# A change to a kernel

A Trainium2 kernel in Tile. Each change is traced through the code before it is run; then its result is given, and at the end why.

## The inputs

From the reference program:

~~~python
kernel_name = 'mk_seq_postln_d1_jaxref_r8_310f0e'
~~~

The reference program's inputs, by name, type and shape:

~~~text
L0_attn_x: float32 [16, 512, 128]
L0_attn_Wq: float32 [128, 128]
L0_attn_Wk: float32 [128, 128]
L0_attn_Wv: float32 [128, 128]
L0_attn_Wo: float32 [128, 128]
L0_attn_G1: float32 [128, 8]
L0_attn_G2: float32 [8, 128]
L0_attn_gamma: float32 [128]
L0_attn_beta: float32 [128]
L0_attn_theta: float32 [16, 1, 8]
L0_ffn_router_w: float32 [8, 128]
L0_ffn_rg: float32 [8, 128, 512]
L0_ffn_ru: float32 [8, 128, 512]
L0_ffn_rd: float32 [8, 512, 128]
L0_ffn_sg: float32 [128, 1024]
L0_ffn_su: float32 [128, 1024]
L0_ffn_sd: float32 [1024, 128]
~~~

## The kernel

This version passes the check below.

~~~python
import math
from contextlib import ExitStack
import concourse.bass as bass
import concourse.tile as tile
from concourse import mybir
from concourse.bass import ds, ts
from concourse.masks import make_identity
from concourse._compat import with_exitstack
F32 = mybir.dt.float32
I32 = mybir.dt.int32
AF = mybir.ActivationFunctionType
ALU = mybir.AluOpType
AX = mybir.AxisListType
PSUM = bass.MemoryType.PSUM
DRAM = bass.MemoryType.DRAM
ORDERED = {mybir.EngineType.PE, mybir.EngineType.Activation, mybir.EngineType.DVE, mybir.EngineType.Pool}
P = 128
B, N, D = 16, 512, 128
NC = N // P
T = B * N
NT = T // P
E, CAP, IR, IS = 8, 1280, 512, 1024
NS = CAP // P
NSLOT = E * CAP
LN_EPS = 1e-5
RMS_EPS = 2.0 ** -23
FLT_MIN = 2.0 ** -126
C1 = 6.28125
C2 = 2029.0 / 2 ** 20
C3 = 2.0 * math.pi - C1 - C2
MAGIC = 1.5 * 2.0 ** 23
PI_BELOW = 3.141592
@with_exitstack
def tile_kernel(
    ctx: ExitStack,
    tc: tile.TileContext,
    x: bass.AP,
    xt: bass.AP,
    wqkv: bass.AP,
    wo: bass.AP,
    g1t: bass.AP,
    g2: bass.AP,
    gamma: bass.AP,
    beta: bass.AP,
    theta: bass.AP,
    router_t: bass.AP,
    rg: bass.AP,
    ru: bass.AP,
    rd: bass.AP,
    sg: bass.AP,
    su: bass.AP,
    sd: bass.AP,
    out: bass.AP,
):
    nc = tc.nc
    outv = out.rearrange("(t p) d -> p t d", p=P)
    keep = ctx.enter_context(tc.tile_pool(name="keep", bufs=1))
    dram = ctx.enter_context(tc.tile_pool(name="dram", bufs=1, space=DRAM))
    small = ctx.enter_context(tc.tile_pool(name="small", bufs=4))
    hp = ctx.enter_context(tc.tile_pool(name="hid", bufs=3))
    sp = ctx.enter_context(tc.tile_pool(name="sil", bufs=2))
    xg_dram = dram.tile([NSLOT, D], F32, name="xg_dram")
    y_dram = dram.tile([NSLOT + P, D], F32, name="y_dram")
    ident = keep.tile([P, P], F32, name="ident")
    make_identity(nc, ident)
    neghalf = keep.tile([P, NT], F32, name="neghalf")
    nc.gpsimd.memset(neghalf, -0.5)
    x1 = keep.tile([P, NT, D], F32, name="x1")
    x1T = keep.tile([P, T], F32, name="x1T")
    base = x1T.rearrange("p (t d) -> p t d", d=D)
    rms = keep.tile([P, NT], F32, name="rms")
    logits = keep.tile([P, NT, E], F32, name="logits")
    wts = keep.tile([P, 2, NT], F32, name="wts")
    idx = keep.tile([P, 2, NT], I32, name="idx")
    sg_sb = keep.tile([P, IS], F32, name="sg_sb")
    su_sb = keep.tile([P, IS], F32, name="su_sb")
    sd_sb = keep.tile([P, IS // P, D], F32, name="sd_sb")
    def ln_stats(src, mv, n):
        st = small.tile([P, n, 6], F32, tag="st", name="st")
        for c in range(n):
            nc.vector.bn_stats(st[:, c, :], src[:, c, :])
        for c in range(n):
            nc.vector.bn_aggr(mv[:, c, :], st[:, c, :])
    def rstd_of(var, n, eps):
        ve = small.tile([P, n], F32, tag="ve", name="ve")
        nc.vector.tensor_scalar(ve, var, eps, None, ALU.add)
        r = small.tile([P, n], F32, tag="rstd", name="rstd")
        nc.gpsimd.tensor_tensor(r, ve, neghalf[:, :n], ALU.pow)
        return r
    def shared_steps(b):
        h = {}
        up, down = [], []
        seq = x1T[:, ts(b, N)]
        half = IS // P // 2
        def gate_half(i):
            if i % half == 0:
                h[i // half] = hp.tile([P, half, N], F32, tag="h", name=f"h_{b}_{i}")
            pool, tag = home["g"]
            pg = pool.tile([P, N], F32, tag=tag, name=f"pg_{b}_{i}")
            nc.tensor.matmul(pg, sg_sb[:, ts(i, P)], seq, start=True, stop=True)
            sl = sp.tile([P, N], F32, tag="sl", name=f"sl_{b}_{i}")
            nc.scalar.activation(sl, pg, AF.Silu)
            h["s", i] = sl
        def up_half(i):
            pool, tag = home["u"]
            pu = pool.tile([P, N], F32, tag=tag, name=f"pu_{b}_{i}")
            nc.tensor.matmul(pu, su_sb[:, ts(i, P)], seq, start=True, stop=True)
            nc.vector.tensor_tensor(h[i // half][:, i % half, :], h.pop(("s", i)), pu, ALU.mult)
        def down_half(c, k):
            if k == 0:
                pool, tag = home["d"]
                h["d"] = pool.tile([P, D], F32, tag=tag, name=f"pd_{b}_{c}")
            pd = h["d"]
            for i in range(k * half, k * half + half):
                nc.tensor.matmul(
                    pd, h[k][:, i - k * half, ts(c, P)], sd_sb[:, i, :], start=(i == 0), stop=(i == IS // P - 1)
                )
            if k == 1:
                t = b * NC + c
                nc.vector.tensor_tensor(base[:, t, :], pd, x1[:, t, :], ALU.add)
                done.add(t)
        for i in range(IS // P):
            up.append((b, UP_NS, lambda i=i: gate_half(i)))
            up.append((b, UP_NS, lambda i=i: up_half(i)))
        for c in range(NC):
            for k in range(2):
                down.append((b, DOWN_NS, lambda c=c, k=k: down_half(c, k)))
        return up, down
    home = {}
    done = set()
    UP_NS, DOWN_NS = 860, 440
    def shared_order(seqs):
        steps, behind = [], []
        for b in seqs:
            up, down = shared_steps(b)
            steps += up[:4] + behind + up[4:]
            behind = down
        return steps + behind
    feed = shared_order(range(B))
    groups = [(0, 4), (4, 8), (8, 11), (11, 13), (13, 15), (15, 16)]
    with ExitStack() as ph:
        cst = ph.enter_context(tc.tile_pool(name="cst", bufs=1))
        wk1 = ph.enter_context(tc.tile_pool(name="wk1", bufs=1))
        wk2 = ph.enter_context(tc.tile_pool(name="wk2", bufs=2))
        wk3 = ph.enter_context(tc.tile_pool(name="wk3", bufs=3))
        xp = ph.enter_context(tc.tile_pool(name="xp", bufs=4))
        etp = ph.enter_context(tc.tile_pool(name="etp", bufs=8))
        rp = ph.enter_context(tc.tile_pool(name="route", bufs=1))
        ps_e = ph.enter_context(tc.tile_pool(name="ps_e", bufs=4, space=PSUM))
        ps_w = ph.enter_context(tc.tile_pool(name="ps_w", bufs=4, space=PSUM))
        home.update(g=(ps_w, "w"), u=(ps_w, "w"), d=(ps_w, "w"))
        xs, xts = {}, {}
        def load_xT(b):
            xts[b] = xT = wk2.tile([P, N], F32, tag="xT", name=f"xT_{b}")
            nc.sync.dma_start(xT, xt[b])
        def load_x(b):
            xs[b] = x_sb = xp.tile([P, NC, D], F32, tag="x_sb", name=f"x_{b}")
            nc.sync.dma_start(x_sb, x[b].rearrange("(c p) d -> p c d", p=P))
        with tc.manual_schedule(engines=ORDERED):
            th_sb = cst.tile([P, D], F32, name="th_sb")
            nc.sync.dma_start(th_sb, theta.partition_broadcast(P))
            W = cst.tile([P, 4, D], F32, name="W")
            nc.scalar.dma_start(W[:, 0:3, :], wqkv.rearrange("p (a d) -> p a d", d=D))
            load_xT(0)
            g1t_sb = cst.tile([8, D], F32, name="g1t_sb")
            nc.scalar.dma_start(g1t_sb, g1t)
            g2_sb = cst.tile([8, D], F32, name="g2_sb")
            nc.scalar.dma_start(g2_sb, g2)
            half_pi = cst.tile([P, 1], F32, name="half_pi")
            nc.vector.memset(half_pi, math.pi / 2)
            warm = cst.tile([P, 1], F32, name="warm")
            nc.scalar.activation(warm, half_pi, AF.Silu)
            load_x(0)
            wo_sb = cst.tile([P, D], F32, name="wo_sb")
            rw_sb = cst.tile([P, 32], F32, name="rw_sb")
            nc.gpsimd.memset(rw_sb, 0.0)
            gam = cst.tile([P, D], F32, name="gam")
            bet = cst.tile([P, D], F32, name="bet")
            load_xT(1)
            load_x(1)
            nc.sync.dma_start(wo_sb, wo)
            nc.sync.dma_start(rw_sb[:, 0:E], router_t)
            nc.sync.dma_start(gam, gamma.partition_broadcast(P))
            nc.sync.dma_start(bet, beta.partition_broadcast(P))
            posi = cst.tile([P, NC], I32, name="posi")
            nc.gpsimd.iota(posi, pattern=[[P, NC]], base=0, channel_multiplier=1)
            pos = cst.tile([P, NC], F32, name="pos")
            nc.vector.tensor_copy(pos, posi)
            rowi = cst.tile([P, 1], I32, name="rowi")
            nc.gpsimd.iota(rowi, pattern=[[0, 1]], base=0, channel_multiplier=1)
            nc.vector.tensor_scalar(rowi, rowi, 16, None, ALU.bitwise_and)
            bitf = cst.tile([P, 1], F32, name="bitf")
            nc.vector.tensor_copy(bitf, rowi)
            par = cst.tile([P, 2], F32, name="par")
            nc.vector.tensor_scalar(par[:, 0:1], bitf, -1.0 / 16, 1.0, ALU.mult, ALU.add)
            nc.vector.tensor_scalar(par[:, 1:2], bitf, 1.0 / 16, None, ALU.mult)
            expi = cst.tile([P, E], I32, name="expi")
            nc.gpsimd.iota(expi, pattern=[[1, E]], base=0, channel_multiplier=0)
            expf = cst.tile([P, E], F32, name="expf")
            nc.vector.tensor_copy(expf, expi)
            first = cst.tile([P, E], F32, name="first")
            nc.vector.tensor_scalar(first, expf, -1.0, float(E), ALU.mult, ALU.add)
            startrow = cst.tile([P, E], F32, name="startrow")
            nc.vector.tensor_scalar(startrow, expf, float(CAP), float(-NSLOT), ALU.mult, ALU.add)
            count = cst.tile([P, E], F32, name="count")
            nc.vector.memset(count, 0.0)
            ones = cst.tile([P, P], F32, name="ones")
            nc.vector.memset(ones, 1.0)
            causal = cst.tile([P, P], F32, name="causal")
            nc.gpsimd.affine_select(
                causal, ones, pattern=[[1, P]], compare_op=ALU.is_ge, fill=0.0, base=0, channel_multiplier=-1
            )
            tri = cst.tile([P, P], F32, name="tri")
            nc.gpsimd.affine_select(
                tri, ones, pattern=[[1, P]], compare_op=ALU.is_gt, fill=0.0, base=0, channel_multiplier=-1
            )
            bmask = cst.tile([P, 64], F32, name="bmask")
            nc.gpsimd.memset(bmask, 1.0)
            nc.gpsimd.affine_select(
                bmask, bmask, pattern=[[-16, 8], [0, 8]], compare_op=ALU.is_ge, fill=0.0, base=0, channel_multiplier=1
            )
            nc.gpsimd.affine_select(
                bmask, bmask, pattern=[[16, 8], [0, 8]], compare_op=ALU.is_ge, fill=0.0, base=15, channel_multiplier=-1
            )
            NVP = 4
            vpads = []
            for i in range(NVP):
                vp = cst.tile([P, 4, 4, 40], F32, name=f"vpad{i}")
                nc.gpsimd.memset(vp, 0.0)
                vpads.append(vp)
            zer = cst.tile([P, D], F32, name="zer")
            nc.vector.memset(zer, 0.0)
            nc.sync.dma_start(y_dram[ds(NSLOT, P), :], zer)
            pg = ps_w.tile([P, D], F32, tag="w", name="pg12")
            nc.tensor.matmul(pg, g1t_sb, g2_sb, start=True, stop=True)
            cst_tok = cst.tile([P, NC, 2, 16, 2, 8], F32, name="cst_tok")
            ang = wk1.tile([P, NC, D], F32, tag="o", name="ang")
            turns_ = wk1.tile([P, NC, D], F32, tag="w", name="turns")
            for c0, c1 in ((0, 1), (1, NC)):
                a, k = ang[:, c0:c1, :], turns_[:, c0:c1, :]
                for c in range(c0, c1):
                    nc.vector.tensor_scalar(ang[:, c, :], th_sb, pos[:, c : c + 1], None, ALU.mult)
                nc.vector.tensor_scalar(k, a, 1.0 / (2.0 * math.pi), MAGIC, ALU.mult, ALU.add)
                nc.vector.tensor_scalar(k, k, MAGIC, None, ALU.subtract)
                for part in (C1, C2, C3):
                    nc.vector.scalar_tensor_tensor(a, k, -part, a, ALU.mult, ALU.add)
                nc.vector.tensor_scalar(a, a, -PI_BELOW, PI_BELOW, ALU.max, ALU.min)
                nc.vector.scalar_tensor_tensor(k, a, -1.0, a, ALU.mult, ALU.max)
                for c in range(c0, c1):
                    for s, (from_, scale, bias) in enumerate([(turns_, -1.0, half_pi), (ang, 1.0, 0.0)]):
                        nc.scalar.activation(
                            cst_tok[:, c, 0, :, s, :], from_[:, c, :].rearrange("p (h d) -> p h d", d=8), AF.Sin,
                            scale=scale, bias=bias,
                        )
                if c0 == 0:
                    nc.vector.tensor_copy(W[:, 3, :], pg)
            for c0, c1 in ((0, 1), (1, NC)):
                nc.vector.tensor_copy(
                    cst_tok[:, c0:c1, 1].rearrange("p c h s d -> p c (h s d)"),
                    cst_tok[:, c0:c1, 0].rearrange("p c h s d -> p c (h s d)"),
                )
            nc.vector.tensor_scalar(wo_sb, wo_sb, 0.5, None, ALU.mult)
        hats, qkt, ets, states, gates, oTs = {}, {}, {}, {}, {}, {}
        def project(t):
            b, c = divmod(t, NC)
            pq = ps_w.tile([P, 4, D], F32, tag="w", name=f"pq_{t}")
            nc.tensor.matmul(
                pq.rearrange("p a d -> p (a d)"), xts[b][:, ts(c, P)], W.rearrange("p a d -> p (a d)"),
                start=True, stop=True,
            )
            qk = wk2.tile([P, 2 * D], F32, tag="qk", name=f"qk_{t}")
            nc.scalar.activation(qk, pq[:, 0:2, :].rearrange("p a d -> p (a d)"), AF.Silu)
            if c == 0:
                gates[b] = wk2.tile([P, NC, D], F32, tag="gate", name=f"gate_{b}")
            nc.scalar.activation(gates[b][:, c, :], pq[:, 3, :], AF.Tanh, scale=0.5)
            nc.scalar.copy(
                vpads[t % NVP][:, :, :, 0:8], pq[:, 2, :].rearrange("p (a b d) -> p a b d", a=4, b=4)
            )
            hats[t] = hat = wk2.tile([P, 2, 2 * D], F32, tag="hat", name=f"hat_{t}")
            nc.vector.tensor_tensor(
                hat.rearrange("p a (h s d) -> p (a h) s d", s=2, d=8),
                qk.rearrange("p (h d) -> p h d", d=8).unsqueeze(2).to_broadcast([P, 32, 2, 8]),
                cst_tok[:, c].rearrange("p a h s d -> p (a h) s d"),
                ALU.mult,
            )
        def turn_over(t):
            hat = hats[t]
            pt = ps_w.tile([P, 2, 2, P], F32, tag="w", name=f"pt_{t}")
            for a in range(2):
                for s in range(2):
                    nc.tensor.transpose(pt[:, a, s, :], hat[:, a, ts(s, P)], ident)
            kT = wk2.tile([P, 2, P], F32, tag="kT", name=f"kT_{t}")
            nc.scalar.copy(kT, pt[:, 1])
            q2 = wk2.tile([P, 2, 2, P], F32, tag="q2", name=f"q2_{t}")
            for j in range(2):
                nc.scalar.activation(q2[:, :, j, :], pt[:, 0], AF.Copy, scale=par[:, j : j + 1])
            qT = wk3.tile([P, 2, P], F32, tag="qT", name=f"qT_{t}")
            nc.scalar.copy(qT, pt[:, 0])
            qkt[t] = (kT, q2, qT)
        def remember(t):
            b, c = divmod(t, NC)
            hat = hats.pop(t)
            if c + 1 == NC:
                return
            vp = vpads[t % NVP]
            pst = ps_w.tile([P, 2, 64], F32, tag="w", name=f"pst_{t}")
            for s in range(2):
                for i in range(4):
                    nc.tensor.matmul(
                        pst[32 * i : 32 * i + 32, s, :], hat[:, 1, ds(s * P + 32 * i, 32)],
                        vp[:, 2 * s : 2 * s + 2, :, 0:8], start=True, stop=True,
                    )
            states[t] = new = wk3.tile([P, 2, 64], F32, tag="state", name=f"state_{t}")
            mask = bmask.unsqueeze(1).to_broadcast([P, 2, 64])
            if c == 0:
                nc.vector.tensor_tensor(new, pst, mask, ALU.mult)
            else:
                add = wk2.tile([P, 2, 64], F32, tag="add", name=f"add_{t}")
                nc.vector.tensor_tensor(add, pst, mask, ALU.mult)
                nc.gpsimd.tensor_tensor(new, states[t - 1], add, ALU.add)
        def energies(t):
            kT, q2, _ = qkt[t]
            pes = [ps_e.tile([P, 4, P], F32, tag="e", name=f"pe_{t}_{g}") for g in range(4)]
            for s in range(2):
                for g in range(4):
                    rows = slice(32 * g, 32 * g + 32)
                    nc.tensor.matmul(
                        pes[g][:, 2 * s : 2 * s + 2, :], kT[rows, s, :], q2[rows, s, :, :], start=True, stop=True
                    )
            ets[t] = []
            for g in range(4):
                et = etp.tile([P, 4, P], F32, tag="et", name=f"et_{t}_{g}")
                nc.vector.tensor_tensor(et, pes[g], causal.unsqueeze(1).to_broadcast([P, 4, P]), ALU.mult)
                ets[t].append(et)
        def values(t):
            b, c = divmod(t, NC)
            et, vpf = ets.pop(t), vpads[t % NVP].rearrange("p a b d -> p (a b d)")
            _, _, qT = qkt.pop(t)
            pout = ps_w.tile([P, P], F32, tag="w", name=f"pout_{t}")
            if c > 0:
                state = states.pop(t - 1) if c == NC - 1 else states[t - 1]
                for a in (0, 2, 1, 3):
                    s = a // 2
                    nc.tensor.matmul(
                        pout[32 * a : 32 * a + 32, :], state[:, s, ts(a % 2, 32)], qT[:, s, :],
                        start=True, stop=False,
                    )
            for gg in range(2):
                for j in range(2):
                    for a in (0, 2, 1, 3):
                        s, g = a // 2, 2 * (a % 2) + gg
                        at = a * 160 + 32 * (2 * gg + j)
                        nc.tensor.matmul(
                            pout[32 * a : 32 * a + 32, :], vpf[:, at : at + 32], et[g][:, 2 * s + j, :],
                            start=(c == 0 and gg == 0 and j == 0), stop=(gg == 1 and j == 1),
                        )
            if c == 0:
                oTs[b] = wk2.tile([P, N], F32, tag="oT", name=f"oT_{b}")
            nc.scalar.copy(oTs[b][:, ts(c, P)], pout)
        def after(b):
            mine = slice(b * NC, b * NC + NC)
            oT, gate, x_sb = oTs.pop(b), gates.pop(b), xs.pop(b)
            po = ps_w.tile([P, NC, D], F32, tag="w", name=f"po_{b}")
            for c in range(NC):
                nc.tensor.matmul(po[:, c, :], oT[:, ts(c, P)], wo_sb, start=True, stop=True)
            nc.gpsimd.tensor_tensor(x_sb, x_sb, bet.unsqueeze(1).to_broadcast([P, NC, D]), ALU.add)
            yield
            o = wk1.tile([P, NC, D], F32, tag="o", name=f"o_{b}")
            nc.vector.scalar_tensor_tensor(o, gate, 1.0, po, ALU.add, ALU.mult)
            yield
            mv = small.tile([P, NC, 2], F32, tag="mv", name="mv")
            ln_stats(o, mv, NC)
            r = rstd_of(mv[:, :, 1], NC, LN_EPS)
            yield
            w = wk1.tile([P, NC, D], F32, tag="w", name=f"w_{b}")
            for c in range(NC):
                nc.vector.scalar_tensor_tensor(
                    w[:, c, :], o[:, c, :], mv[:, c, 0:1], gam, ALU.subtract, ALU.mult
                )
            yield
            for c in range(NC):
                nc.vector.scalar_tensor_tensor(
                    w[:, c, :], w[:, c, :], r[:, c : c + 1], x_sb[:, c, :], ALU.mult, ALU.add
                )
            yield
            mv2 = small.tile([P, NC, 2], F32, tag="mv2", name="mv2")
            ln_stats(w, mv2, NC)
            r2 = rstd_of(mv2[:, :, 1], NC, LN_EPS)
            yield
            yield
            nb = small.tile([P, NC], F32, tag="nb", name="nb")
            nc.vector.scalar_tensor_tensor(nb, mv2[:, :, 0], -1.0, r2, ALU.mult, ALU.mult)
            for c in range(NC):
                nc.scalar.activation(
                    x1[:, b * NC + c, :], w[:, c, :], AF.Identity, bias=nb[:, c : c + 1], scale=r2[:, c : c + 1]
                )
            sq = small.tile([P, NC], F32, tag="sq", name="sq")
            nc.vector.tensor_tensor(sq, r2, r2, ALU.mult)
            nc.vector.tensor_tensor(sq, sq, mv2[:, :, 1], ALU.mult)
            nc.vector.tensor_scalar(sq, sq, RMS_EPS, None, ALU.add)
            nc.gpsimd.tensor_tensor(rms[:, mine], sq, neghalf[:, :NC], ALU.pow)
            yield
            px1 = ps_w.tile([P, N], F32, tag="w", name=f"px1_{b}")
            for c in range(NC):
                nc.tensor.transpose(px1[:, ts(c, P)], x1[:, b * NC + c, :], ident)
            nc.scalar.copy(x1T[:, ts(b, N)], px1)
            yield "narrow"
            plg = ps_w.tile([P, P], F32, tag="w", name=f"plg_{b}")
            for c in range(NC):
                nc.tensor.matmul(
                    plg[32 * c : 32 * c + 32, :], rw_sb, x1T[:, ds(b * N + c * P, P)], start=True, stop=True
                )
            lg = wk1.tile([P, P], F32, tag="lg", name=f"lg_{b}")
            nc.scalar.copy(lg, plg)
            yield
            plt = ps_w.tile([P, NC, 32], F32, tag="w", name=f"plt_{b}")
            nc.tensor.transpose(plt.rearrange("p c e -> p (c e)"), lg, ident)
            nc.vector.tensor_copy(logits[:, mine, :], plt[:, :, 0:E])
        def route(b0, b1):
            t0, n = b0 * NC, (b1 - b0) * NC
            mine = slice(t0, t0 + n)
            def wide(name):
                return rp.tile([P, n, E], F32, tag=name, name=f"{name}_{b0}")
            def narrow(name):
                return rp.tile([P, n], F32, tag=name, name=f"{name}_{b0}")
            def by_token(t):
                return t.unsqueeze(2).to_broadcast([P, n, E])
            def by_expert(t):
                return t.unsqueeze(1).to_broadcast([P, n, E])
            prob = wide("prob")
            nc.vector.tensor_tensor(prob, logits[:, mine, :], by_token(rms[:, mine]), ALU.mult)
            yield
            top = narrow("top")
            nc.vector.tensor_reduce(top, prob, AX.X, ALU.max)
            yield
            nc.vector.tensor_tensor(prob, prob, by_token(top), ALU.subtract)
            yield "exp"
            nc.scalar.activation(prob, prob, AF.Exp)
            yield "wait"
            tot = narrow("tot")
            nc.vector.tensor_reduce(tot, prob, AX.X, ALU.add)
            yield
            nc.vector.reciprocal(tot, tot)
            yield
            nc.vector.tensor_tensor(prob, prob, by_token(tot), ALU.mult)
            yield
            nc.vector.scalar_tensor_tensor(prob, prob, FLT_MIN, prob, ALU.is_ge, ALU.mult)
            yield
            hots, tops = [], []
            tmp = wide("tmp")
            for k in range(2):
                m = narrow(f"m{k}")
                nc.vector.tensor_reduce(m, prob, AX.X, ALU.max)
                yield
                nc.vector.tensor_tensor(tmp, prob, by_token(m), ALU.is_equal)
                yield
                nc.vector.tensor_tensor(tmp, tmp, by_expert(first), ALU.mult)
                yield
                f = narrow(f"f{k}")
                nc.vector.tensor_reduce(f, tmp, AX.X, ALU.max)
                yield
                hot = wide(f"hot{k}")
                nc.vector.tensor_tensor(hot, tmp, by_token(f), ALU.is_equal)
                yield
                if k == 0:
                    nc.vector.scalar_tensor_tensor(prob, hot, -4.0, prob, ALU.mult, ALU.add)
                    yield
                hots.append(hot)
                tops.append(m)
            sel = wide("sel")
            nc.vector.tensor_tensor(sel, hots[0], hots[1], ALU.add)
            yield "wait"
            self_ = sel.rearrange("p t e -> p (t e)")
            pin = ps_w.tile([P, 2, n, E], F32, tag="w", name=f"pin_{b0}")
            nc.tensor.matmul(pin[:, 0].rearrange("p t e -> p (t e)"), tri, self_, start=True, stop=True)
            nc.tensor.matmul(pin[:, 1].rearrange("p t e -> p (t e)"), ones, self_, start=True, stop=True)
            inside = rp.tile([P, 2, n, E], F32, tag="inside", name=f"inside_{b0}")
            nc.scalar.copy(inside, pin)
            both = narrow("both")
            nc.vector.tensor_tensor(both, tops[0], tops[1], ALU.add)
            yield
            nc.vector.reciprocal(both, both)
            yield
            for k in range(2):
                nc.vector.tensor_tensor(wts[:, k, mine], tops[k], both, ALU.mult)
                yield
            sums = [rp.tile([P, n + 1, E], F32, tag=f"sum{i}", name=f"sum{i}_{b0}") for i in range(2)]
            nc.vector.tensor_copy(sums[0][:, 0, :], count)
            yield
            nc.vector.tensor_copy(sums[0][:, 1:, :], inside[:, 1])
            yield
            step, a = 1, 0
            while step <= n:
                s0, s1 = sums[a], sums[1 - a]
                nc.vector.tensor_tensor(s1[:, step:, :], s0[:, step:, :], s0[:, : n + 1 - step, :], ALU.add)
                nc.vector.tensor_copy(s1[:, :step, :], s0[:, :step, :])
                yield
                step, a = 2 * step, 1 - a
            nc.vector.tensor_copy(count, sums[a][:, n, :])
            rank = sums[a][:, :n, :]
            nc.vector.tensor_tensor(rank, rank, inside[:, 0], ALU.add)
            yield
            nc.vector.tensor_scalar(tmp, rank, float(CAP), None, ALU.is_lt)
            yield
            nc.vector.tensor_tensor(rank, rank, by_expert(startrow), ALU.add)
            yield
            nc.vector.tensor_tensor(rank, rank, tmp, ALU.mult)
            yield
            for k in range(2):
                nc.vector.tensor_tensor(tmp, rank, hots[k], ALU.mult)
                yield
                f = narrow(f"slot{k}")
                nc.vector.tensor_reduce(f, tmp, AX.X, ALU.add)
                yield
                nc.vector.tensor_scalar(idx[:, k, mine], f, float(NSLOT), None, ALU.add)
                scatters.extend((k, t) for t in range(t0, t0 + n))
                yield
        def scatter(k, t):
            i = nc.gpsimd.indirect_dma_start(
                out=xg_dram[:, :],
                out_offset=bass.IndirectOffsetOnAxis(ap=idx[:, k, t : t + 1], axis=0),
                in_=x1[:, t, :],
                in_offset=None,
                bounds_check=NSLOT - 1,
                oob_is_err=False,
            )
            tc.declare_no_dep(i.ins, group="scatter", reason="rows of different slots")
            tc.add_to_no_dep_group("scatter", i.ins)
        scatters = []
        ready = {}
        turns, todo, told = [], [], {}
        def advance(gens, slot=None):
            for g in list(gens):
                if told.get(id(g)) == slot:
                    told[id(g)] = next(g, gens)
                    if told[id(g)] is gens:
                        gens.remove(g)
                        del told[id(g)]
        def shared(t, n=1):
            ns = 0
            for _ in range(n):
                if feed and ready.get(feed[0][0], 10 ** 9) <= t:
                    _, took, f = feed.pop(0)
                    f()
                    ns += took
            return ns
        def sprinkle(t, n, slot=None):
            for _ in range(n):
                if not todo or t < todo[0][0]:
                    return
                g = todo[0][1]
                if told.get(id(g)) not in (None, slot):
                    return
                r = told[id(g)] = next(g, todo)
                if r is todo:
                    todo.pop(0)
                    del told[id(g)]
                if r is not None:
                    return
        def stopped(*what):
            if todo and told.get(id(todo[0][1])) in what:
                told[id(todo[0][1])] = None
                return True
            return False
        with tc.manual_schedule(engines=ORDERED):
            for t in range(-2, NT + 1):
                coming, here, left = 0 <= t + 2 < NT, 0 <= t < NT, 0 <= t - 1 < NT
                stopped("wait")
                if coming:
                    if (t + 2) % NC == 0 and 2 <= (t + 2) // NC + 1 < B:
                        load_xT((t + 2) // NC + 1)
                        load_x((t + 2) // NC + 1)
                    project(t + 2)
                if t == 2:
                    nc.sync.dma_start(sg_sb, sg)
                    nc.sync.dma_start(su_sb, su)
                    nc.sync.dma_start(sd_sb, sd.rearrange("(c p) d -> p c d", p=P))
                shared(t)
                sprinkle(t, 2)
                if 0 <= t + 1 < NT:
                    turn_over(t + 1)
                shared(t)
                advance(turns)
                if here:
                    energies(t)
                if stopped("exp"):
                    sprinkle(t, 1)
                if left:
                    values(t - 1)
                if 0 <= t + 1 < NT:
                    remember(t + 1)
                advance(turns, "narrow")
                advance(turns)
                sprinkle(t, 3)
                for _ in range(3):
                    if scatters:
                        scatter(*scatters.pop(0))
                if left and (t - 1) % NC == NC - 1:
                    b = (t - 1) // NC
                    turns.append(after(b))
                    ready[b] = t + 6
                    for b0, b1 in groups:
                        if b == b1 - 1:
                            todo.append([t + 7, route(b0, b1)])
            begun, sent, t, over = 0, 0, NT + 1, 12
            while turns or todo or scatters or over:
                if not (turns or todo or scatters):
                    over -= 1
                begun += shared(t) or UP_NS
                stopped("wait")
                if stopped("exp"):
                    sprinkle(t, 1)
                if t % 2 == 0:
                    advance(turns, "narrow")
                    advance(turns)
                if not turns and todo:
                    todo[0][0] = t
                sprinkle(t, 4)
                if scatters and begun >= sent:
                    scatter(*scatters.pop(0))
                    sent = max(sent, begun - 1300) + 1300
                t += 1
    with ExitStack() as ph:
        wp = ph.enter_context(tc.tile_pool(name="wexp", bufs=2))
        ep = ph.enter_context(tc.tile_pool(name="eio", bufs=2))
        esp = ph.enter_context(tc.tile_pool(name="esil", bufs=3))
        gp = ph.enter_context(tc.tile_pool(name="gath", bufs=12))
        fp = ph.enter_context(tc.tile_pool(name="fin", bufs=3))
        ps_g = ph.enter_context(tc.tile_pool(name="ps_g", bufs=3, space=PSUM))
        ps_d = ph.enter_context(tc.tile_pool(name="ps_d", bufs=2, space=PSUM))
        parts = [(0, 512), (512, 512), (1024, 256)]
        def rows_of(e):
            rg_sb = wp.tile([P, IR], F32, tag="rg", name=f"rg_{e}")
            nc.sync.dma_start(rg_sb, rg[e])
            ru_sb = wp.tile([P, IR], F32, tag="ru", name=f"ru_{e}")
            nc.sync.dma_start(ru_sb, ru[e])
            rd_sb = wp.tile([P, IR // P, D], F32, tag="rd", name=f"rd_{e}")
            nc.sync.dma_start(rd_sb, rd[e].rearrange("(c p) d -> p c d", p=P))
            xg = wp.tile([P, NS, D], F32, tag="xg", name=f"xg_{e}")
            nc.sync.dma_start(xg, xg_dram[ts(e, CAP), :].rearrange("(c p) d -> p c d", p=P))
            xgT = ep.tile([P, CAP], F32, tag="xgT", name=f"xgT_{e}")
            for o0, n in parts:
                pt = ps_d.tile([P, N], F32, tag="d", name=f"ept_{e}_{o0}")
                for c in range(n // P):
                    nc.tensor.transpose(pt[:, ts(c, P)], xg[:, o0 // P + c, :], ident)
                nc.vector.tensor_copy(xgT[:, ds(o0, n)], pt[:, :n])
            return rg_sb, ru_sb, rd_sb, xgT
        ready = rows_of(0)
        for e in range(E):
            rg_sb, ru_sb, rd_sb, xgT = ready
            y = ep.tile([P, NS, D], F32, tag="y", name=f"y_{e}")
            for o0, n in parts:
                h = ep.tile([P, IR // P, N], F32, tag="eh", name=f"eh_{e}_{o0}")
                for i in range(IR // P):
                    pg = ps_g.tile([P, N], F32, tag="g", name=f"peg_{e}_{o0}_{i}")
                    nc.tensor.matmul(pg[:, :n], rg_sb[:, ts(i, P)], xgT[:, ds(o0, n)], start=True, stop=True)
                    pu = ps_g.tile([P, N], F32, tag="u", name=f"peu_{e}_{o0}_{i}")
                    nc.tensor.matmul(pu[:, :n], ru_sb[:, ts(i, P)], xgT[:, ds(o0, n)], start=True, stop=True)
                    sl = esp.tile([P, N], F32, tag="sl", name=f"esl_{e}_{o0}_{i}")
                    nc.scalar.activation(sl[:, :n], pg[:, :n], AF.Silu)
                    nc.vector.tensor_tensor(h[:, i, :n], sl[:, :n], pu[:, :n], ALU.mult)
                if o0 == parts[-1][0] and e + 1 < E:
                    ready = rows_of(e + 1)
                pd = ps_d.tile([P, NC, D], F32, tag="d", name=f"ped_{e}_{o0}")
                for c in range(n // P):
                    for i in range(IR // P):
                        nc.tensor.matmul(
                            pd[:, c, :], h[:, i, ts(c, P)], rd_sb[:, i, :],
                            start=(i == 0), stop=(i == IR // P - 1),
                        )
                nc.scalar.copy(y[:, o0 // P : (o0 + n) // P, :], pd[:, : n // P, :])
            nc.scalar.dma_start(y_dram[ts(e, CAP), :].rearrange("(c p) d -> p c d", p=P), y)
        pairs, stats, outs = {}, {}, {}
        def gather(t):
            pairs[t] = ys = gp.tile([P, 2, D], F32, tag="y", name=f"y_{t}")
            for k in range(2):
                nc.gpsimd.indirect_dma_start(
                    out=ys[:, k, :],
                    out_offset=None,
                    in_=y_dram[:, :],
                    in_offset=bass.IndirectOffsetOnAxis(ap=idx[:, k, t : t + 1], axis=0),
                    bounds_check=NSLOT,
                    oob_is_err=False,
                )
        def add_up(t):
            ys = pairs.pop(t)
            for k in range(2):
                nc.vector.scalar_tensor_tensor(
                    base[:, t, :], ys[:, k, :], wts[:, k, t : t + 1], base[:, t, :], ALU.mult, ALU.add
                )
            lot = lot_of[t]
            if t == lot[0]:
                stats[lot] = small.tile([P, NC, 2], F32, tag="mv", name="mv")
            ln_stats(base[:, t : t + 1, :], stats[lot][:, t - lot[0] : t - lot[0] + 1, :], 1)
        def root(lot):
            n = lot[1] - lot[0]
            outs[lot] = rstd_of(stats[lot][:, :n, 1], n, LN_EPS)
        def put_out(lot):
            n = lot[1] - lot[0]
            mv, rs = stats.pop(lot), outs.pop(lot)
            nb = small.tile([P, n], F32, tag="nb", name="nb")
            nc.vector.scalar_tensor_tensor(nb, mv[:, :n, 0], -1.0, rs, ALU.mult, ALU.mult)
            res = fp.tile([P, n, D], F32, tag="res", name=f"res_{lot[0]}")
            for c in range(n):
                nc.scalar.activation(
                    res[:, c, :], base[:, lot[0] + c, :], AF.Identity, bias=nb[:, c : c + 1], scale=rs[:, c : c + 1]
                )
                if c == n - 1:
                    nc.sync.dma_start(outv[:, lot[0] : lot[1], :], res)
                yield
        lots = [(b * NC, b * NC + NC) for b in range(B - 1)] + [(t, t + 1) for t in range(NT - NC, NT)]
        lot_of = {t: lot for lot in lots for t in range(*lot)}
        home.update(g=(ps_g, "g"), u=(ps_g, "u"), d=(ps_d, "d"))
        with tc.manual_schedule(engines=ORDERED):
            now, PER, LAG = 0, 2700, 14000
            due, leaving, at = [], [], {}
            g, a = 0, 0
            while feed or a < NT or due or leaving:
                if feed:
                    _, took, f = feed.pop(0)
                    f()
                    now += took
                else:
                    now += 1500
                if g < NT and now >= PER * g:
                    gather(g)
                    at[g] = now
                    g += 1
                if a < g and now >= at[a] + LAG and a in done:
                    add_up(a)
                    lot = lot_of[a]
                    if a == lot[1] - 1:
                        wait = 2500 if feed else 0
                        due.append((now + wait, lambda lot=lot: root(lot)))
                        due.append((now + 3 * wait, lambda lot=lot: leaving.append(put_out(lot))))
                    a += 1
                while due and min(due, key=lambda d: d[0])[0] <= now:
                    d = min(due, key=lambda d: d[0])
                    due.remove(d)
                    d[1]()
                for _ in range(1 if feed else NC):
                    if leaving and next(leaving[0], due) is due:
                        leaving.pop(0)
def kernel(**inputs):
    import numpy as _np
    import concourse.bacc as _bacc
    import concourse.tile as _tile
    from concourse import mybir as _mybir
    from concourse.bass_utils import run_bass_kernel_spmd as _run
    a = {k.removeprefix("L0_").removeprefix("attn_").removeprefix("ffn_"): _np.asarray(v) for k, v in inputs.items()}
    arrays = {
        "x": a["x"],
        "xt": a["x"].transpose(0, 2, 1),
        "wqkv": _np.concatenate([a["Wq"], a["Wk"], a["Wv"]], axis=1),
        "wo": a["Wo"],
        "g1t": a["G1"].T,
        "g2": a["G2"],
        "gamma": a["gamma"],
        "beta": a["beta"],
        "theta": a["theta"].reshape(128),
        "router_t": a["router_w"].T,
        "rg": a["rg"],
        "ru": a["ru"],
        "rd": a["rd"],
        "sg": a["sg"],
        "su": a["su"],
        "sd": a["sd"],
    }
    arrays = {k: _np.ascontiguousarray(v) for k, v in arrays.items()}
    nc = _bacc.Bacc("TRN2", target_bir_lowering=False, num_devices=1)
    args = [
        nc.dram_tensor(k, v.shape, _mybir.dt.from_np(v.dtype), kind="ExternalInput").ap()
        for k, v in arrays.items()
    ]
    o = nc.dram_tensor("o", (T, D), _mybir.dt.float32, kind="ExternalOutput").ap()
    with _tile.TileContext(nc) as tc:
        tile_kernel(tc, *args, o)
    r = _run(nc, [arrays], core_ids=[0])
    return r.results[0]["o"].reshape(B, N, D)
~~~

## The check

Each version is built for the chip and then run in the instruction-level simulator with its race detector on. The run must end, and the outputs must be finite and agree with the reference within bounds. A version can fail by a data race, a semaphore race, a deadlock, NaN or inf, wrong values, a read of memory that it has not written, or a refusal by the build. The simulator fills memory that was never written with NaN and refuses most reads of bytes that still belong to an earlier tile. Tile gives a tile its slot at its first write; tiles of one tag take their slots in the order in which the code first writes them, while other ready work may be reordered; a deadlock over slots is found when the kernel is built.

## Change 1, to the kernel above

~~~diff
--- before.py
+++ after.py
@@ -137,7 +137,7 @@
             behind = down
         return steps + behind
     feed = shared_order(range(B))
-    groups = [(0, 4), (4, 8), (8, 11), (11, 13), (13, 15), (15, 16)]
+    groups = [(0, 4), (4, 8), (8, 10), (10, 12), (12, 14), (14, 15), (15, 16)]
     with ExitStack() as ph:
         cst = ph.enter_context(tc.tile_pool(name="cst", bufs=1))
         wk1 = ph.enter_context(tc.tile_pool(name="wk1", bufs=1))
@@ -204,6 +204,11 @@
             nc.vector.tensor_scalar(startrow, expf, float(CAP), float(-NSLOT), ALU.mult, ALU.add)
             count = cst.tile([P, E], F32, name="count")
             nc.vector.memset(count, 0.0)
+            goes_on = {}
+            for n in sorted({(b1 - b0) * NC for b0, b1 in groups}):
+                goes_on[n] = cst.tile([P, E, n + 1], F32, name=f"goes_on{n}")
+                nc.gpsimd.memset(goes_on[n], 1.0)
+                nc.gpsimd.memset(goes_on[n][:, :, 0], 0.0)
             ones = cst.tile([P, P], F32, name="ones")
             nc.vector.memset(ones, 1.0)
             causal = cst.tile([P, P], F32, name="causal")
@@ -416,6 +421,7 @@
             plt = ps_w.tile([P, NC, 32], F32, tag="w", name=f"plt_{b}")
             nc.tensor.transpose(plt.rearrange("p c e -> p (c e)"), lg, ident)
             nc.vector.tensor_copy(logits[:, mine, :], plt[:, :, 0:E])
+            normed.add(b)
         def route(b0, b1):
             t0, n = b0 * NC, (b1 - b0) * NC
             mine = slice(t0, t0 + n)
@@ -446,75 +452,64 @@
             yield
             nc.vector.scalar_tensor_tensor(prob, prob, FLT_MIN, prob, ALU.is_ge, ALU.mult)
             yield
-            hots, tops = [], []
+            tops = rp.tile([P, 2, n], F32, tag="tops", name=f"tops_{b0}")
+            hots = rp.tile([P, 2, n, E], F32, tag="hots", name=f"hots_{b0}")
             tmp = wide("tmp")
             for k in range(2):
-                m = narrow(f"m{k}")
-                nc.vector.tensor_reduce(m, prob, AX.X, ALU.max)
+                nc.vector.tensor_reduce(tops[:, k, :], prob, AX.X, ALU.max)
                 yield
-                nc.vector.tensor_tensor(tmp, prob, by_token(m), ALU.is_equal)
+                nc.vector.tensor_tensor(tmp, prob, by_token(tops[:, k, :]), ALU.is_equal)
                 yield
                 nc.vector.tensor_tensor(tmp, tmp, by_expert(first), ALU.mult)
                 yield
-                f = narrow(f"f{k}")
+                f = narrow("f")
                 nc.vector.tensor_reduce(f, tmp, AX.X, ALU.max)
                 yield
-                hot = wide(f"hot{k}")
-                nc.vector.tensor_tensor(hot, tmp, by_token(f), ALU.is_equal)
+                nc.vector.tensor_tensor(hots[:, k], tmp, by_token(f), ALU.is_equal)
                 yield
                 if k == 0:
-                    nc.vector.scalar_tensor_tensor(prob, hot, -4.0, prob, ALU.mult, ALU.add)
+                    nc.vector.scalar_tensor_tensor(prob, hots[:, 0], -4.0, prob, ALU.mult, ALU.add)
                     yield
-                hots.append(hot)
-                tops.append(m)
             sel = wide("sel")
-            nc.vector.tensor_tensor(sel, hots[0], hots[1], ALU.add)
+            nc.vector.tensor_tensor(sel, hots[:, 0], hots[:, 1], ALU.add)
             yield "wait"
             self_ = sel.rearrange("p t e -> p (t e)")
             pin = ps_w.tile([P, 2, n, E], F32, tag="w", name=f"pin_{b0}")
             nc.tensor.matmul(pin[:, 0].rearrange("p t e -> p (t e)"), tri, self_, start=True, stop=True)
             nc.tensor.matmul(pin[:, 1].rearrange("p t e -> p (t e)"), ones, self_, start=True, stop=True)
-            inside = rp.tile([P, 2, n, E], F32, tag="inside", name=f"inside_{b0}")
-            nc.scalar.copy(inside, pin)
+            tots = rp.tile([P, E, n + 1], F32, tag="tots", name=f"tots_{b0}")
+            nc.scalar.copy(tots[:, :, 1:], pin[:, 1].rearrange("p t e -> p e t"))
+            inside = wide("inside")
+            nc.scalar.copy(inside, pin[:, 0])
+            nc.vector.tensor_copy(tots[:, :, 0], count)
             both = narrow("both")
-            nc.vector.tensor_tensor(both, tops[0], tops[1], ALU.add)
+            nc.vector.tensor_tensor(both, tops[:, 0, :], tops[:, 1, :], ALU.add)
             yield
             nc.vector.reciprocal(both, both)
             yield
-            for k in range(2):
-                nc.vector.tensor_tensor(wts[:, k, mine], tops[k], both, ALU.mult)
-                yield
-            sums = [rp.tile([P, n + 1, E], F32, tag=f"sum{i}", name=f"sum{i}_{b0}") for i in range(2)]
-            nc.vector.tensor_copy(sums[0][:, 0, :], count)
-            yield
-            nc.vector.tensor_copy(sums[0][:, 1:, :], inside[:, 1])
-            yield
-            step, a = 1, 0
-            while step <= n:
-                s0, s1 = sums[a], sums[1 - a]
-                nc.vector.tensor_tensor(s1[:, step:, :], s0[:, step:, :], s0[:, : n + 1 - step, :], ALU.add)
-                nc.vector.tensor_copy(s1[:, :step, :], s0[:, :step, :])
-                yield
-                step, a = 2 * step, 1 - a
-            nc.vector.tensor_copy(count, sums[a][:, n, :])
-            rank = sums[a][:, :n, :]
-            nc.vector.tensor_tensor(rank, rank, inside[:, 0], ALU.add)
-            yield
-            nc.vector.tensor_scalar(tmp, rank, float(CAP), None, ALU.is_lt)
-            yield
-            nc.vector.tensor_tensor(rank, rank, by_expert(startrow), ALU.add)
-            yield
-            nc.vector.tensor_tensor(rank, rank, tmp, ALU.mult)
-            yield
-            for k in range(2):
-                nc.vector.tensor_tensor(tmp, rank, hots[k], ALU.mult)
-                yield
-                f = narrow(f"slot{k}")
-                nc.vector.tensor_reduce(f, tmp, AX.X, ALU.add)
-                yield
-                nc.vector.tensor_scalar(idx[:, k, mine], f, float(NSLOT), None, ALU.add)
-                scatters.extend((k, t) for t in range(t0, t0 + n))
-                yield
+            nc.vector.tensor_tensor(wts[:, :, mine], tops, both.unsqueeze(1).to_broadcast([P, 2, n]), ALU.mult)
+            yield
+            sums = rp.tile([P, E, n + 1], F32, tag="sums", name=f"sums_{b0}")
+            nc.vector.tensor_tensor_scan(
+                sums.rearrange("p e t -> p (e t)"), goes_on[n].rearrange("p e t -> p (e t)"),
+                tots.rearrange("p e t -> p (e t)"), 0.0, ALU.mult, ALU.add,
+            )
+            yield
+            rank = wide("rank")
+            nc.vector.tensor_tensor(rank, sums[:, :, :n].rearrange("p e t -> p t e"), inside, ALU.add)
+            nc.vector.tensor_copy(count, sums[:, :, n])
+            yield
+            nc.vector.tensor_tensor(tmp, rank, by_expert(startrow), ALU.add)
+            yield
+            nc.vector.scalar_tensor_tensor(tmp, rank, float(CAP), tmp, ALU.is_lt, ALU.mult)
+            yield
+            nc.vector.tensor_tensor(hots, hots, tmp.unsqueeze(1).to_broadcast([P, 2, n, E]), ALU.mult)
+            yield
+            slot = rp.tile([P, 2, n], F32, tag="slot", name=f"slot_{b0}")
+            nc.vector.tensor_reduce(slot, hots, AX.X, ALU.add)
+            yield
+            nc.vector.tensor_scalar(idx[:, :, mine], slot, float(NSLOT), None, ALU.add)
+            scatters.extend((k, t) for t in range(t0, t0 + n) for k in range(2))
         def scatter(k, t):
             i = nc.gpsimd.indirect_dma_start(
                 out=xg_dram[:, :],
@@ -529,6 +524,7 @@
         scatters = []
         ready = {}
         turns, todo, told = [], [], {}
+        normed = set()
         def advance(gens, slot=None):
             for g in list(gens):
                 if told.get(id(g)) == slot:
@@ -546,7 +542,7 @@
             return ns
         def sprinkle(t, n, slot=None):
             for _ in range(n):
-                if not todo or t < todo[0][0]:
+                if not todo or todo[0][0] not in normed:
                     return
                 g = todo[0][1]
                 if told.get(id(g)) not in (None, slot):
@@ -576,7 +572,7 @@
                     nc.sync.dma_start(su_sb, su)
                     nc.sync.dma_start(sd_sb, sd.rearrange("(c p) d -> p c d", p=P))
                 shared(t)
-                sprinkle(t, 2)
+                sprinkle(t, 3)
                 if 0 <= t + 1 < NT:
                     turn_over(t + 1)
                 shared(t)
@@ -591,8 +587,8 @@
                     remember(t + 1)
                 advance(turns, "narrow")
                 advance(turns)
-                sprinkle(t, 3)
-                for _ in range(3):
+                sprinkle(t, 4)
+                for _ in range(4 if t > NT - 10 else 3):
                     if scatters:
                         scatter(*scatters.pop(0))
                 if left and (t - 1) % NC == NC - 1:
@@ -601,7 +597,7 @@
                     ready[b] = t + 6
                     for b0, b1 in groups:
                         if b == b1 - 1:
-                            todo.append([t + 7, route(b0, b1)])
+                            todo.append((b, route(b0, b1)))
             begun, sent, t, over = 0, 0, NT + 1, 12
             while turns or todo or scatters or over:
                 if not (turns or todo or scatters):
@@ -613,8 +609,6 @@
                 if t % 2 == 0:
                     advance(turns, "narrow")
                     advance(turns)
-                if not turns and todo:
-                    todo[0][0] = t
                 sprinkle(t, 4)
                 if scatters and begun >= sent:
                     scatter(*scatters.pop(0))
~~~

### Trace

1. The diff in order.
 - `groups` becomes seven groups with n = 16, 16, 8, 8, 8, 4, 4.
 - `goes_on[n]` tiles [P, E, n+1] are added in `cst`, each with two Pool memsets.
 - `after` ends with `normed.add(b)`.
 - `route` has new tiles `tops`, `hots`, `tots`, `inside`, `sums`, `rank`, `slot` in pool `rp` (bufs=1). The doubling loop becomes one `tensor_tensor_scan`. PSUM tile `pin` (tag "w") is read by two ScalarE copies.
 - `scatters.extend` moves after one combined `idx` write.
 - `sprinkle` gates on `normed` instead of a time, its counts rise, `todo` holds tuples, and `todo[0][0] = t` goes.

2. Groups. They cover 0-4, 4-8, 8-10, 10-12, 12-14, 14-15 and 15-16 with no gap. The keys of `goes_on` are {4, 8, 16}, and `n = (b1 - b0) * NC` in `route` always hits one. The outer loop variable `n` in `tile_kernel` is shadowed wherever a helper uses `n`, since `route`, `ln_stats`, `rstd_of`, `shared`, `sprinkle`, `rows_of`, `root` and `put_out` each bind their own.

3. Space. `goes_on` adds 8·17·4 + 8·9·4 + 8·5·4 = 544 + 288 + 160 = 992 bytes. `rp` before: 3 wide at 512, two hots 1024, inside 1024, sums 1088, nine narrow 576, about 5248. After: 5 wide 2560, 4 narrow 256, tops 128, hots 1024, tots 544, sums 544, slot 128, about 5184. Growth is about 0.9 KiB. The first phase's other pools sum to about 197,500 bytes: keep 81,920; small 1,152; hid and sil 28,672; cst 26,368; wk1 to wk3 34,816; xp and etp 24,576. The new total is about 203,700 against the roughly 208 KiB (212,992) that the Trainium skill's SBUF page gives, so about 9 KiB remains.

4. The scan. Is the prefix the same as the doubling loop's? `tots[:, :, 1:]` gets the per-tile totals and `tots[:, :, 0]` gets `count`; all n+1 columns per expert are written, by ScalarE and VectorE, before the scan reads. The flat order is expert-major. `goes_on` is 0 at column 0 and 1 elsewhere, so state = g·state + tots restarts at each expert with `count[e]`. For n = 4, columns are count, count+T0, count+T0+T1, and so on up to column 4 = count+T0+..+T3. Thus `sums[:, :, t]` is the exclusive prefix for tile t, which is what `rank` needs, and `sums[:, :, n]` is the new `count`. The last expert has no spill because its column 0 is reset too. Values are integers below 2^24, hence exact in fp32.

5. Does the scan's operand shape hold? `sums`, `goes_on[n]` and `tots` are whole tiles, so "p e t -> p (e t)" merges contiguous dims to 136, 72 or 40 elements. All start at partition 0, so the cross-quadrant warning for two SBUF inputs does not apply. All are SBUF fp32, and VectorE is a legal engine.

6. `goes_on` memsets: 1.0 everywhere, then 0.0 in column 0, both on Pool. Each Q7 core owns the same 16 partitions in both, and Tile also tracks the overlapping writes. The scan on VectorE depends on both through Tile.

7. Slot arithmetic. Before: (rank + startrow)·(rank < CAP). Now `tmp = rank + startrow`, then `scalar_tensor_tensor(tmp, rank, CAP, tmp, is_lt, mult)` gives (rank < CAP)·tmp. For e = 3, rank 5: 3·1280 − 10240 + 5 = −6395; plus NSLOT gives 3845. For rank 1300 the product is 0 and idx = 10240 = NSLOT, dropped by the scatter and pointing at the zeroed rows for the gather. `hots·tmp` reduced over E gives one nonzero term. `hots` is multiplied in place only after `sel` has read it, and the output pattern equals the input pattern element for element.

8. Top-two logic. `f` is one tag used twice with bufs=1. Trip k=0 reads it in `is_equal` into `hots[:, 0]` before trip k=1 writes the next tile, both on VectorE in program order, so the release precedes the request. `prob` is lowered with `hots[:, 0]` before k=1. `tops[:, k, :]` is written before each read. The repeated tile name matches the repeated "mv" and "ve" names elsewhere; the tag decides the slot.

9. `pin`. For n = 16 it is 2·16·8·4 = 1024 bytes, inside one bank. Two matmuls start separate groups with disjoint columns; each is a single matmul with start and stop, and a later `first_mm` clears only bits, not data, so the first half's numbers survive as the Trainium skill's PSUM page says. ScalarE reads both halves after Tile's wait, and the strided "p t e -> p e t" read has two free dims. The slot is released after those two copies, issued right behind.

10. Slots across routes. Only `todo[0]` advances, so route i+1 first writes `hots`, `tots` and the rest after all of route i's instructions are issued. ScalarE's write to the new `tots` waits for the old scan, an earlier VectorE instruction; no backward edge arises. `count` is read into `tots` after the earlier route's copy into it, on one engine and tracked.

11. Control flow. Does a missing final `yield` break `sprinkle`? `next(g, todo)` returns the sentinel, `todo.pop(0)` and `del told[...]` run, and it returns because r is not None. The `scatters.extend` has already run. "wait" and "exp" are still cleared by `stopped`, which reads only `todo[0][1]`. Tuples suffice because the assignment `todo[0][0] = t` is gone.

12. The gate. Could a route be issued before its logits? `normed.add(b)` follows the `logits` copy, and `rms` was written some yields earlier. The group's last b is tested; earlier sequences started at least four trips sooner and advance at the same rate, so they finish first. A route therefore never reads unwritten `logits`. In the tail, `turns` is advanced every second trip until empty, so b = 14 and 15 enter `normed` and the loop ends.

13. Combined writes `wts[:, :, mine]` and `idx[:, :, mine]` are strided over k. If dependency tracking took a bounding range, a later write would merely wait for earlier scatters, already issued on Pool; no cycle forms. Scatters now follow the whole `idx` write, and each (k, t) pair is queued once, 128 in all. The rows differ per slot as before.

14. Weighing. No step produced a fault. The riskiest new access is the scan over `tots` with resets by `goes_on`; it is closed by `nc.gpsimd.memset(goes_on[n][:, :, 0], 0.0)` with `nc.vector.tensor_copy(tots[:, :, 0], count)`. The residual risk is a builder rule on an operand form. The forecast is a pass.

Verdict before the run: it passes the check (chance of passing: 88 in 100).

### Result

The version passed the check.

## Why change 1 passed

A near version read memory that it had not written, or went out of bounds:

~~~text
RuntimeError: Attempt to read data for sbuf tensor logits_81 (id: 11) accessed memory that's uninitialized
~~~

From that version to this one:

~~~diff
--- before.py
+++ after.py
@@ -422,4 +422,5 @@
             nc.tensor.transpose(plt.rearrange("p c e -> p (c e)"), lg, ident)
             nc.vector.tensor_copy(logits[:, mine, :], plt[:, :, 0:E])
+            normed.add(b)
         def route(b0, b1):
             t0, n = b0 * NC, (b1 - b0) * NC
@@ -524,4 +525,5 @@
         ready = {}
         turns, todo, told = [], [], {}
+        normed = set()
         def advance(gens, slot=None):
             for g in list(gens):
@@ -541,5 +543,5 @@
         def sprinkle(t, n, slot=None):
             for _ in range(n):
-                if not todo or t < todo[0][0]:
+                if not todo or todo[0][0] not in normed:
                     return
                 g = todo[0][1]
@@ -596,5 +598,5 @@
                     for b0, b1 in groups:
                         if b == b1 - 1:
-                            todo.append([t + 7, route(b0, b1)])
+                            todo.append((b, route(b0, b1)))
             begun, sent, t, over = 0, 0, NT + 1, 12
             while turns or todo or scatters or over:
@@ -608,6 +610,4 @@
                     advance(turns, "narrow")
                     advance(turns)
-                if not turns and todo:
-                    todo[0][0] = t
                 sprinkle(t, 4)
                 if scatters and begun >= sent:
~~~

The easiest place to break is the start of a route. Its first instruction, `nc.vector.tensor_tensor(prob, logits[:, mine, :], by_token(rms[:, mine]), ALU.mult)`, needs every sequence of the group in `logits`, and it is issued by `sprinkle`, while `logits` is filled by `after`, a separate generator advanced on its own schedule.

Tile orders a read after writes already traced. A read traced before its write has no producer to wait for, so issue order in the Python code decides. That follows from the code and the message.

This version adds `normed.add(b)` directly after `nc.vector.tensor_copy(logits[:, mine, :], plt[:, :, 0:E])` and makes `sprinkle` return while `todo[0][0] not in normed`. The entry `(b, route(b0, b1))` carries the group's last sequence, and earlier sequences' `after` generators start earlier and advance in list order.

The near version gated on `t < todo[0][0]` with `t + 7`, and in the tail set `todo[0][0] = t` once `turns` was empty. Its run stopped with a read of uninitialized `logits_81`: the time gate let a route read before the copy. Likely this happened in the tail, where `turns` advance only on even trips while `t` rises every trip; the message does not name the pair.

On a chip. No chip run of this version is shown, and a pass in the simulator leaves that open.

The trace in hindsight. The forecast was right. Step 12 decided it: the gate follows the `logits` copy, and the near run shows that exact read failing without it. Step 10 says "Only `todo[0]` advances, so route i+1 first writes"; that agrees with `sprinkle`.

Step 13 says "each (k, t) pair is queued once, 128 in all": with NT = 64 and two k, 128 is right, so the count stands. Recounted, the scan columns of step 4, the slot 3845 of step 7 and the 1024 bytes of step 9 also hold. 

The pass settles the builder-rule doubt of step 14 about the scan's operands, as far as build and simulator go. The space total of step 3 rests on pool sums whose tiles are not itemized there; the build accepted it.

To carry over. When a generator-driven schedule changes how fast a consumer is issued, check that its start is gated on the producer having been issued, not on a trip count, and follow the tail loop, where the two advance at different rates.
